# A change to a kernel

A Trainium2 kernel in Tile. Each change is traced through the code before it is run; then its result is given, and at the end why.

## The inputs

From the reference program:

~~~python
kernel_name = 'mk_decoder_preln_d4_seqx_r8_cc23e3'
~~~

The reference program's inputs, by name, type and shape:

~~~text
x: float32 [16, 100, 128]
ctx_768: float32 [16, 1444, 96]
mask_BxS_bf1: bool [16, 100]
mask_BxS2_bf1: bool [16, 1444]
L0_attn_ln_g: float32 [128]
L0_attn_ln_b: float32 [128]
L0_attn_w_qkv: float32 [384, 128]
L0_attn_b_qkv: float32 [384]
L0_attn_w_ent: float32 [1, 128]
L0_attn_b_ent: float32 [1]
L0_attn_w_out: float32 [128, 128]
L0_attn_b_out: float32 [128]
L0_xattn_Wq: float32 [128, 1024]
L0_xattn_Wk: float32 [96, 1024]
L0_xattn_Wv: float32 [96, 1024]
L0_xattn_Wo: float32 [1024, 128]
L0_xattn_bo: float32 [128]
L0_ffn_gate_w: float32 [128, 8]
L0_ffn_gate_b: float32 [8]
L0_ffn_w1: float32 [8, 128, 512]
L0_ffn_w3: float32 [8, 128, 512]
L0_ffn_w2: float32 [8, 512, 128]
L1_attn_w_attn: float32 [384, 128]
L1_attn_w_proj: float32 [128, 128]
L1_xattn_Wq: float32 [128, 128]
L1_xattn_bq: float32 [128]
L1_xattn_Wk: float32 [128, 96]
L1_xattn_bk: float32 [128]
L1_xattn_Wv: float32 [128, 96]
L1_xattn_bv: float32 [128]
L1_ffn_gate_w: float32 [16, 128]
L1_ffn_expert_bias: float32 [16]
L1_ffn_w1: float32 [16, 64, 128]
L1_ffn_b1: float32 [16, 64]
L1_ffn_w2: float32 [16, 128, 64]
L1_ffn_b2: float32 [16, 128]
L1_ffn_w3: float32 [16, 64, 128]
L1_ffn_b3: float32 [16, 64]
L1_ffn_sw1: float32 [128, 128]
L1_ffn_sb1: float32 [128]
L1_ffn_sw2: float32 [128, 128]
L1_ffn_sb2: float32 [128]
L1_ffn_sw3: float32 [128, 128]
L1_ffn_sb3: float32 [128]
L2_attn_q1_w: float32 [128, 128]
L2_attn_q2_w: float32 [128, 128]
L2_attn_k1_w: float32 [128, 128]
L2_attn_k2_w: float32 [128, 128]
L2_attn_v_w: float32 [256, 128]
L2_attn_c_w: float32 [128, 256]
L2_attn_subln_w: float32 [16]
L2_attn_lq1: float32 [8]
L2_attn_lk1: float32 [8]
L2_attn_lq2: float32 [8]
L2_attn_lk2: float32 [8]
L2_attn_bn_gamma: float32 [128]
L2_attn_bn_beta: float32 [128]
L2_xattn_wq: float32 [128, 128]
L2_xattn_bq: float32 [128]
L2_xattn_wk: float32 [96, 128]
L2_xattn_bk: float32 [128]
L2_xattn_wv: float32 [96, 128]
L2_xattn_bv: float32 [128]
L2_xattn_wo: float32 [128, 128]
L2_xattn_bo: float32 [128]
L2_ffn_router_w: float32 [8, 128]
L2_ffn_router_b: float32 [8]
L2_ffn_w1: float32 [8, 128, 512]
L2_ffn_b1: float32 [8, 512]
L2_ffn_w2: float32 [8, 512, 128]
L2_ffn_b2: float32 [8, 128]
L2_ffn_gamma: float32 [128]
L2_ffn_beta: float32 [128]
L3_attn_Wq: float32 [128, 128]
L3_attn_bq: float32 [128]
L3_attn_Wk: float32 [128, 128]
L3_attn_bk: float32 [128]
L3_attn_Wv: float32 [128, 128]
L3_attn_bv: float32 [128]
L3_attn_Wo: float32 [128, 128]
L3_attn_bo: float32 [128]
L3_xattn_Wq: float32 [128, 128]
L3_xattn_Wk: float32 [96, 128]
L3_xattn_Wv: float32 [96, 128]
L3_xattn_W_film_in: float32 [128, 256]
L3_xattn_b_film_in: float32 [256]
L3_xattn_W_film_out: float32 [128, 256]
L3_xattn_b_film_out: float32 [256]
L3_xattn_g_norm_in: float32 [128]
L3_xattn_b_norm_in: float32 [128]
L3_xattn_g_norm_out: float32 [128]
L3_xattn_b_norm_out: float32 [128]
L3_xattn_g_ffn: float32 [128]
L3_xattn_b_ffn: float32 [128]
L3_xattn_W1: float32 [128, 512]
L3_xattn_b1: float32 [512]
L3_xattn_W2: float32 [512, 128]
L3_xattn_b2: float32 [128]
L3_xattn_log_dt: float32 [128]
L3_xattn_A_re: float32 [128, 64]
L3_xattn_A_im: float32 [128, 64]
L3_xattn_C_re: float32 [128, 64]
L3_xattn_C_im: float32 [128, 64]
L3_xattn_D_skip: float32 [128]
L3_xattn_mod_gate: float32 []
L3_ffn_wg: float32 [8, 128]
L3_ffn_bg: float32 [8]
L3_ffn_Wgate: float32 [8, 512, 128]
L3_ffn_Wup: float32 [8, 512, 128]
L3_ffn_Wdown: float32 [8, 128, 512]
~~~

## The kernel

This version passes the check below. Parts that the changes do not touch are left out, as marked.

~~~python
import math
from contextlib import ExitStack
import numpy as np
import concourse.bass as bass
import concourse.tile as tile
from concourse import bass_utils, mybir
F32 = mybir.dt.float32
U8 = mybir.dt.uint8
AF = mybir.ActivationFunctionType
ALU = mybir.AluOpType
AX = mybir.AxisListType
PSUM = bass.MemoryType.PSUM
B, S, D = 16, 100, 128
NT = B * S
G4 = 4 * S
NG = B // 4
CK = 1444
CD = 96
CA = CD + 1
NCH = 12
CKP = NCH * 128
NH = 16
# ... lines 23 to 25 left out
def _pack(parts, axis):
    at, n = {}, 0
    for name, a in parts:
        at[name] = (n, a.shape[axis])
        n += a.shape[axis]
    return np.ascontiguousarray(np.concatenate([a for _, a in parts], axis=axis)), at
def _layout(i):
# ... lines 33 to 60 left out
    cols = [
# ... lines 62 to 71 left out
        ("log_dt", col(i["L3_xattn_log_dt"])), ("D", col(i["L3_xattn_D_skip"])),
# ... lines 73 to 75 left out
    arr["colv"], cat = _pack(cols, 1)
# ... lines 77 to 82 left out
    consts = [
        ("ident", (p == q)), ("hmask", p // 8 == np.arange(NH)[None, :]), ("tri", tri), ("tri3", tri3),
# ... lines 85 to 107 left out
    def cross(tag, wqT, wk, wv, nh, bq, wo):
        d = wqT.shape[0] // nh
        parts = [("q", heads(wqT, nh).reshape(d, -1)), ("k", heads(wk.T, nh).reshape(d, -1))]
        if bq is not None:
            parts.append(("bq", np.ascontiguousarray(bq.reshape(nh, d).T)))
        if wo is not None:
            parts += [("v", heads(wv.T, nh).reshape(d, -1)), ("o", heads(wo, nh).reshape(d, -1))]
        arr[tag], at = _pack(parts, 1)
        return at
# ... lines 117 to 126 left out
    hm, so = np.zeros((4, 32, 4), f), np.zeros((4, 32, 4, NH, 9), f)
    uk, uv = up(i["L2_xattn_wk"], i["L2_xattn_bk"]), up(i["L2_xattn_wv"], i["L2_xattn_bv"])
    for r in range(4):
        for a in range(4):
# ... lines 131 to 137 left out
            so[r, o + np.arange(9), a, h, np.arange(9)] = 1.0
    arr["l2x"], xat["l2x"] = _pack([
        ("q", qa.reshape(128, 256)), ("bq", qb.reshape(128, 2)), ("hm", hm.reshape(128, 4)),
        ("so", so.reshape(128, 576)), ("wo", i["L2_xattn_wo"])], 1)
# ... lines 142 to 157 left out
class Decoder:
    def __init__(self, tc, ctx, ins, at, out):
        self.tc, self.nc, self.ins, self.out = tc, tc.nc, ins, out
        self.rat, self.cat, self.kat, self.wat, self.xat = at
        nc = self.nc
        cp = self.cp = ctx.enter_context(tc.tile_pool(name="const", bufs=1))
        self.fw = ctx.enter_context(tc.tile_pool(name="fw", bufs=1))
        self.X = cp.tile([S, B, D], F32, name="X")
        nc.sync.dma_start(out=self.X, in_=ins["x"])
# ... lines 167 to 184 left out
        self.ident = self.k("ident")
        self.kern = None
        self.XN = cp.tile([S, B, D], F32, name="XN")
        self.XT = cp.tile([128, NT], F32, name="XT")
# ... lines 189 to 196 left out
    def c(self, n, j=0, w=1):
        a, _ = self.cat[n]
# ... lines 199 to 202 left out
    def w(self, n, lo=0, width=None):
        a, w = self.wat[n]
        return self.wts[:, a + lo : a + (w if width is None else lo + width)]
# ... lines 206 to 213 left out
        st = pool.tile([S, B, 6], F32, tag="ln_st", name="ln_st")
# ... lines 215 to 225 left out
    def turn(self, psp, src, dst, scale=None, bias=None):
        nc = self.nc
        for g in range(NG):
            ps = psp.tile([128, 512], F32, tag="ps", name="ps_turn")
            for j in range(4):
                nc.tensor.transpose(ps[:, j * S : (j + 1) * S], src[:, 4 * g + j, :], self.ident[:S, :S])
# ... lines 232 to 236 left out
    def add_rows(self, dst, row):
        self.nc.gpsimd.tensor_tensor(dst, dst, row.unsqueeze(1).to_broadcast([S, B, D]), ALU.add)
    def attn_scores(self, b, wp, psS, qT, kT, mask, mode):
# ... lines 240 to 248 left out
        for g in range(2):
            ps = psS.tile([128, 2, 512], F32, tag="s", name="ps_s")
# ... lines 251 to 266 left out
        mx = wp.tile([S, NH], F32, tag="mx", name="mx")
        nc.vector.tensor_reduce(mx, sc, AX.X, ALU.max)
        nc.gpsimd.tensor_tensor(sc, sc, mx.unsqueeze(2).to_broadcast([S, NH, S]), ALU.subtract)
# ... lines 270 to 274 left out
    def attn_pv(self, wp, psT, psO, sc, va, dv):
        nc = self.nc
        pt = wp.tile([S, NH, S], F32, tag="pt", name="pt")
        for g in range(4):
            ps = psT.tile([128, 512], F32, tag="ps", name="ps_pt")
            for j in range(4):
                nc.tensor.transpose(ps[:S, j * S : (j + 1) * S], sc[:, 4 * g + j, :], self.ident[:S, :S])
            self.copy(pt[:, 4 * g : 4 * g + 4, :].rearrange("p h k -> p (h k)"), ps[:S, :G4])
        po = psO.tile([128, 512], F32, tag="po", name="ps_pv")
        pv = po[:S, : NH * (dv + 1)].rearrange("p (h e) -> p h e", h=NH)
        for h in range(NH):
            nc.tensor.matmul(pv[:, h, :], lhsT=pt[:, h, :], rhs=va[:, h, :], start=True, stop=True)
# ... lines 287 to 289 left out
    def attn_out(self, b, wp, psT, psO, o, wo, scale):
        nc = self.nc
        n = o.shape[-1] // 128
        ps = psT.tile([128, 512], F32, tag="ps", name="ps_ot")
        for j in range(n):
            nc.tensor.transpose(ps[:, j * S : (j + 1) * S], o[:, j * 128 : (j + 1) * 128], self.ident[:S, :S])
        ot = wp.tile([128, 2 * S], F32, tag="ot", name="ot")
        nc.scalar.copy(ot[:, : n * S], ps[:, : n * S])
        pr = psO.tile([128, 512], F32, tag="po", name="ps_out")
        for j in range(n):
            nc.tensor.matmul(pr[:S, :128], lhsT=ot[:, j * S : (j + 1) * S], rhs=wo[:, j * 128 : (j + 1) * 128],
                             start=(j == 0), stop=(j == n - 1))
        nc.vector.scalar_tensor_tensor(self.X[:, b, :], pr[:S, :128], scale, self.X[:, b, :], ALU.mult, ALU.add)
# ... lines 303 to 305 left out
            ps = psp.tile([128, 512], F32, tag="ps", name="ps_proj")
# ... lines 307 to 314 left out
    def attn_pools(self, st):
        tc = self.tc
        wp = st.enter_context(tc.tile_pool(name="wp", bufs=2))
        w1 = st.enter_context(tc.tile_pool(name="w1", bufs=1))
        psS = st.enter_context(tc.tile_pool(name="psS", bufs=2, space=PSUM))
        psT = st.enter_context(tc.tile_pool(name="psT", bufs=2, space=PSUM))
        psO = st.enter_context(tc.tile_pool(name="psO", bufs=2, space=PSUM))
        return wp, w1, psS, psT, psO
    def l0_attn(self):
        nc = self.nc
        with ExitStack() as st:
            wp, w1, psS, psT, psO = self.attn_pools(st)
            self.ln(w1, self.X, self.XN, 1e-5)
            xn2 = w1.tile([S, B, D], F32, name="xn2")
            self.ln(w1, self.XN, xn2, 1e-6)
            self.turn(psT, xn2, self.XT, self.c("l0_g"), self.c("l0_b"))
            bo = w1.tile([S, D], F32, name="bo")
            nc.gpsimd.tensor_scalar(bo, self.r("l0_bo"), 0.1, None, ALU.mult)
            self.add_rows(self.X, bo)
            qT = w1.tile([128, NT], F32, name="qT")
            kT = w1.tile([128, NT], F32, name="kT")
            self.project(psT, self.w("l0_qkv", 0, 128), self.XT, qT, self.c("l0_bqk", 0), 10.0 / math.sqrt(8.0))
            self.project(psT, self.w("l0_qkv", 128, 128), self.XT, kT, self.c("l0_bqk", 1), 1.0)
# ... lines 338 to 341 left out
            for b in range(B):
                ps = psO.tile([128, 512], F32, tag="po", name="ps_v")
                nc.tensor.matmul(ps[:S, :129], lhsT=self.XT[:, b * S : (b + 1) * S], rhs=self.w("l0_qkv", 256, 129),
# ... lines 345 to 354 left out
            self.attn_loop(wp, psS, psT, psO, qT, kT, self.k("tri")[:S], "add", va, self.w("l0_out"), 0.1)
    def attn_loop(self, wp, psS, psT, psO, qT, kT, mask, mode, va, wo, scale):
        nc = self.nc
        nxt = self.attn_scores(0, wp, psS, qT, kT, mask, mode)
        for b in range(B):
            sc = nxt
            if b + 1 < B:
                nxt = self.attn_scores(b + 1, wp, psS, qT, kT, mask, mode)
            pv, rs = self.attn_pv(wp, psT, psO, sc, va[:, b], 8)
            o = wp.tile([S, NH, 8], F32, tag="o", name="o")
            nc.vector.tensor_tensor(o, pv[:, :, 0:8], rs.unsqueeze(2).to_broadcast([S, NH, 8]), ALU.mult)
            self.attn_out(b, wp, psT, psO, o.rearrange("p h e -> p (h e)"), wo, scale)
    def quant(self, w1, psO, src, n, name):
        nc = self.nc
        s = w1.tile([128, 1], F32, name=f"{name}_s")
        nc.vector.tensor_reduce(s, src, AX.X, ALU.add, apply_absolute_value=True)
        ones = w1.tile([128, 128], F32, tag="ones", name="ones")
        nc.vector.memset(ones, 1.0)
        ps = psO.tile([128, 512], F32, tag="po", name="ps_q")
# ... lines 374 to 385 left out
    def l1_attn(self):
        nc = self.nc
        with ExitStack() as st:
            wp, w1, psS, psT, psO = self.attn_pools(st)
            wq = self.quant(w1, psO, self.w("l1_qkv"), 384, "wq")
            wo = self.quant(w1, psO, self.w("l1_out"), 128, "wo")
            self.ln(w1, self.X, self.XN, 1e-5)
            self.turn(psT, self.XN, self.XT)
            qT = w1.tile([128, NT], F32, name="qT")
            kT = w1.tile([128, NT], F32, name="kT")
            self.project(psT, wq[:, 0:128], self.XT, qT, None, 1.0 / math.sqrt(8.0))
            self.project(psT, wq[:, 128:256], self.XT, kT, None, 1.0)
            va = w1.tile([S, B, NH, 9], F32, name="va")
            nc.gpsimd.memset(va[:, :, :, 8:9], 1.0)
            for b in range(B):
                ps = psO.tile([128, 512], F32, tag="po", name="ps_v")
                nc.tensor.matmul(ps[:S, :128], lhsT=self.XT[:, b * S : (b + 1) * S], rhs=wq[:, 256:384],
                                 start=True, stop=True)
                self.copy(va[:, b, :, 0:8], ps[:S, :128].rearrange("p (h e) -> p h e", h=NH))
            self.attn_loop(wp, psS, psT, psO, qT, kT, self.k("tri")[:S], "add", va, wo, 1.0)
    def l2_attn(self):
        nc = self.nc
        with ExitStack() as st:
            wp, w1, psS, psT, psO = self.attn_pools(st)
            self.ln(w1, self.X, self.XN, 1e-5)
            self.turn(psT, self.XN, self.XT)
            XT = self.XT
            bst = w1.tile([128, NG, 6], F32, name="bst")
            for g in range(NG):
                nc.vector.bn_stats(bst[:, g, :], XT[:, g * G4 : (g + 1) * G4])
# ... lines 416 to 422 left out
            for g in range(NG):
                v = XT[:, g * G4 : (g + 1) * G4]
# ... lines 425 to 427 left out
            for j in range(4):
                d = w1.tile([128, NT], F32, name=f"qk{j}")
                self.project(psT, self.w("l2_qk", 128 * j, 128), XT, d, None, 1.0 / math.sqrt(8.0) if j < 2 else 1.0)
# ... lines 431 to 433 left out
            for b in range(B):
                ps = psO.tile([128, 512], F32, tag="po", name="ps_v")
                nc.tensor.matmul(ps[:S, :256], lhsT=XT[:, b * S : (b + 1) * S], rhs=self.w("l2_v"),
# ... lines 437 to 439 left out
            for j in (1, 2):
                pr = w1.tile([S, 8], F32, name=f"lp{j}")
                nc.vector.tensor_tensor(pr, self.r(f"l2_lq{j}"), self.r(f"l2_lk{j}"), ALU.mult)
                sm = w1.tile([S, 1], F32, name=f"ls{j}")
                nc.vector.tensor_reduce(sm, pr, AX.X, ALU.add)
# ... lines 445 to 451 left out
            def scores(u):
                b, j = divmod(u, 2)
                return self.attn_scores(b, wp, psS, t[j], t[2 + j], None, "none")
            nxt = scores(0)
            for u in range(2 * B):
                b, j = divmod(u, 2)
# ... lines 458 to 460 left out
                pv, rs = self.attn_pv(wp, psT, psO, sc, va[:, b], 16)
                if j == 0:
                    y1 = wp.tile([S, NH, 16], F32, tag="y1", name="y1")
                    nc.vector.tensor_tensor(y1, pv[:, :, 0:16], rs.unsqueeze(2).to_broadcast([S, NH, 16]), ALU.mult)
                    continue
# ... lines 466 to 472 left out
                nc.vector.tensor_reduce(ss[:, b, :], sq, AX.X, ALU.add)
# ... lines 474 to 478 left out
            for b in range(B):
# ... lines 480 to 482 left out
                self.attn_out(b, wp, psT, psO, o.rearrange("p h e -> p (h e)"), self.w("l2_c"), 1.0)
    def l3_attn(self):
        nc = self.nc
        with ExitStack() as st:
            wp, w1, psS, psT, psO = self.attn_pools(st)
            self.ln(w1, self.X, self.XN, 1e-5)
            self.turn(psT, self.XN, self.XT)
            bo = w1.tile([S, D], F32, name="bo")
            nc.gpsimd.tensor_scalar(bo, self.r("l3_bo"), 0.5, None, ALU.mult)
            self.add_rows(self.X, bo)
# ... lines 493 to 497 left out
            for b in range(B):
                ps = psO.tile([128, 512], F32, tag="po", name="ps_v")
                nc.tensor.matmul(ps[:S, :384], lhsT=self.XT[:, b * S : (b + 1) * S], rhs=self.w("l3_qkv"),
# ... lines 501 to 504 left out
                for j in range(2):
                    sq = wp.tile([S, NH, 8], F32, tag="sq", name="sq")
                    nc.gpsimd.tensor_tensor(sq, qk[j][:, b], qk[j][:, b], ALU.mult)
                    nc.vector.tensor_reduce(ss[j][:, b, :], sq, AX.X, ALU.add)
            qkT = []
            for j in range(2):
# ... lines 511 to 521 left out
                self.turn(psT, qk[j].rearrange("p b h e -> p b (h e)"), d)
                qkT.append(d)
            self.attn_loop(wp, psS, psT, psO, qkT[0], qkT[1], self.k("tri3")[:S], "clip", va, self.w("l3_out"), 0.5)
    def xattn_weights(self, tag, nh, d, scale, xw, psA):
        nc, at = self.nc, self.xat[tag]
        raw = self.fw.tile([128, 12288], F32, tag="big", name=f"{tag}_raw")
# ... lines 528 to 530 left out
        for key, (a, w) in at.items():
# ... lines 532 to 535 left out
            ps = psA.tile([128, 512], F32, tag="ps", name="ps_w")
# ... lines 537 to 542 left out
            ps = psA.tile([128, 512], F32, tag="ps", name="ps_w")
# ... lines 544 to 550 left out
        wvo = xw.tile([CA, nh, D], F32, name=f"{tag}_wvo")
        for h0 in range(0, nh, 4):
            m = min(4, nh - h0)
            ps = psA.tile([128, 512], F32, tag="ps", name="ps_w")
            for j in range(m):
                nc.tensor.matmul(ps[:CA, j * D : (j + 1) * D], lhsT=v["v"][:, h0 + j, :], rhs=v["o"][:, h0 + j, :],
                                 start=True, stop=True)
            self.copy(wvo[:, h0 : h0 + m, :].rearrange("p h e -> p (h e)"), ps[:CA, : m * D])
        return wqk, cq, wvo
    def queries(self, b, nh, wqk, cq, wp, psA):
        nc = self.nc
        qk = wp.tile([CA, nh, S], F32, tag="qk", name="qk")
        for h0 in range(0, nh, 4):
            m = min(4, nh - h0)
            ps = psA.tile([128, 512], F32, tag="ps", name="ps_qk")
            for j in range(m):
                nc.tensor.matmul(ps[:CA, j * S : (j + 1) * S], lhsT=wqk[:, h0 + j, :],
                                 rhs=self.XT[:, b * S : (b + 1) * S], start=True, stop=True)
            nc.vector.tensor_tensor(
                qk[:, h0 : h0 + m, :], ps[:CA, : m * S].rearrange("p (h q) -> p h q", h=m),
                cq[:, h0 : h0 + m].unsqueeze(2).to_broadcast([CA, m, S]), ALU.add,
            )
        return qk
    def xattn(self, tag, nh, d, scale, bo, taps=False):
        nc, tc, ins = self.nc, self.tc, self.ins
        with ExitStack() as st:
            xw = st.enter_context(tc.tile_pool(name="xw", bufs=1))
            wp = st.enter_context(tc.tile_pool(name="wp", bufs=2))
            cx = st.enter_context(tc.tile_pool(name="cx", bufs=2))
            psS = st.enter_context(tc.tile_pool(name="psS", bufs=2, space=PSUM))
            psA = st.enter_context(tc.tile_pool(name="psA", bufs=2, space=PSUM))
# ... lines 582 to 590 left out
            self.ln(xw, self.X, self.XN, 1e-5)
            self.turn(psA, self.XN, self.XT)
            if bo is not None:
                self.add_rows(self.X, bo)
            R = nh * S
            units = [(b, r0, min(128, R - r0)) for b in range(B) for r0 in range(0, R, 128)]
            N = len(units)
            ctx, qks, sts, pts, tts = {}, {}, {}, {}, {}
            def fetch(b):
                ct = cx.tile([CA, CK], F32, tag="ct", name="ct")
                nc.sync.dma_start(out=ct[:CD], in_=ins["ctxT"][b, :CD])
                nc.sync.dma_start(out=ct[CD:CA], in_=ins["ctxT"][b, CD:CA])
                cn = cx.tile([128, NCH, CA], F32, tag="cn", name="cn", bufs=3)
                nc.sync.dma_start(out=cn, in_=ins["ctxn"][b])
                ctx[b] = ct, cn
            def scores(u):
                b, r0, nr = units[u]
                if r0 == 0:
                    if b + 1 < B:
                        fetch(b + 1)
                    qks[b] = self.queries(b, nh, wqk, cq, wp, psA)
                q = qks[b].rearrange("p h q -> p (h q)")[:, r0 : r0 + nr]
                ps = psS.tile([128, CKP], F32, tag="s", name="ps_s")
                for n0 in range(0, CK, 512):
                    n1 = min(n0 + 512, CK)
                    nc.tensor.matmul(ps[:nr, n0:n1], lhsT=q, rhs=ctx[b][0][:, n0:n1], start=True, stop=True)
                nm = wp.tile([128, 1], F32, tag="nm", name="nm")
                nc.vector.tensor_reduce(nm[:nr], ps[:nr, :CK], AX.X, ALU.max, negate=True)
                nc.scalar.activation(P[u % 2][:nr, :CK], ps[:nr, :CK], AF.Exp, bias=nm[:nr])
                sts[u] = ps
            def turned(u):
                b, r0, nr = units[u]
                ps = sts.pop(u)
                pt = wp.tile([128, NCH, 128], F32, tag="pt", name="pt")
                p3 = ps.rearrange("p (c q) -> p c q", c=NCH)
                for c in range(NCH):
                    nc.tensor.transpose(p3[:, c, :nr], P[u % 2][:nr, c * 128 : (c + 1) * 128], self.ident[:nr, :nr])
                for g in range(3):
                    o, s = pt[:, 4 * g : 4 * g + 4, :nr], p3[:, 4 * g : 4 * g + 4, :nr]
                    if g == 1:
                        nc.vector.tensor_copy(o, s)
                    else:
                        nc.scalar.copy(o, s)
                pts[u] = pt
            def summed(u):
                b, r0, nr = units[u]
                pt, cn = pts.pop(u), ctx[b][1]
                ps = psA.tile([128, 512], F32, tag="ps", name="ps_t")
                for c in range(NCH):
                    nc.tensor.matmul(ps[:nr, :CA], lhsT=pt[:, c, :nr], rhs=cn[:, c, :],
                                     start=(c == 0), stop=(c == NCH - 1))
                rs = wp.tile([128, 1], F32, tag="rs", name="rs")
                nc.vector.reciprocal(rs[:nr], ps[:nr, CD:CA])
                tn = wp.tile([128, CA], F32, tag="tn", name="tn")
                nc.vector.tensor_scalar(tn[:nr], ps[:nr, :CA], rs[:nr], None, ALU.mult)
                pq = psA.tile([128, 512], F32, tag="ps", name="ps_tt")
                nc.tensor.transpose(pq[:CA, :nr], tn[:nr, :], self.ident[:nr, :nr])
                if r0 == 0:
                    tts[b] = wp.tile([CA, R], F32, tag="tt", name="tt")
                tt = tts[b]
                nc.vector.tensor_copy(tt[:, r0 : r0 + nr], pq[:CA, :nr])
                if r0 + nr == R:
                    po = psA.tile([128, 512], F32, tag="ps", name="ps_o")
                    for h in range(nh):
                        nc.tensor.matmul(po[:S, :D], lhsT=tt[:, h * S : (h + 1) * S], rhs=wvo[:, h, :],
                                         start=(h == 0), stop=(h == nh - 1))
                    nc.vector.tensor_tensor(self.X[:, b, :], po[:S, :D], self.X[:, b, :], ALU.add)
            fetch(0)
            for u in range(N + 2):
                if u < N:
                    scores(u)
                if 1 <= u <= N:
                    turned(u - 1)
                if u >= 2:
                    summed(u - 2)
            if taps:
                self.s4d_kernel(*s4)
    def l2_xattn(self):
        nc, tc, ins = self.nc, self.tc, self.ins
        KC = 121
        keys = [(c, min(c + KC, CK)) for c in range(0, CK, KC)]
        NK, NB = len(keys), 3
        KW = 4 * KC
        wide = [(n, min(n + KW, CK)) for n in range(0, CK, KW)]
        NS, LEAD = 8 * NB, 4
        with ExitStack() as st:
# ... lines 677 to 684 stand in the diff
                t = xw.tile([rows, n], F32, name=f"{tag}_sb")
                nc.sync.dma_start(out=t, in_=ins[tag])
# ... lines 687 to 693 stand in the diff
                ct = cts[b] = cx.tile([CA, CK], F32, tag="ct", name="ct")
                nc.sync.dma_start(out=ct[:CD], in_=ins["ctxT"][b, :CD])
                nc.sync.dma_start(out=ct[CD:CA], in_=ins["ctxT"][b, CD:CA])
            fetch(0)
            fetch(1)
            self.ln(xw, self.X, self.XN, 1e-5)
            for g in range(NG):
                ps = psT.tile([128, 512], F32, tag="t", name="ps_turn")
                for j in range(4):
                    nc.tensor.transpose(ps[:, j * S : (j + 1) * S], self.XN[:, 4 * g + j, :], self.ident[:S, :S])
                self.copy(self.XT[:, g * G4 : (g + 1) * G4], ps[:, :G4])
            self.add_rows(self.X, self.r("l2x_bo"))
            O = psO.tile([128, 512], F32, name="ps_O")
            MX = []
            for j in range(2):
                t = xw.tile([S, 2, 128], F32, name=f"MX{j}")
                nc.gpsimd.memset(t, 0.0)
                MX.append(t)
            Ks, Vs, q0s, q1s = {}, {}, {}, {}
            def queries(b, name, mx=None):
# ... lines 714 to 723 stand in the diff
                    hm[:, :3].unsqueeze(2).to_broadcast([128, 3, S]), ALU.add, ALU.mult,
                )
                nc.vector.tensor_scalar(q[:, 3, :], ps[:, S : 2 * S], bq[:, 1:2], hm[:, 3:4], ALU.add, ALU.mult)
                return q
            def projections(b):
                if b >= 0:
                    ct = cts.pop(b)
                    V = Vs[b] = wp.tile([KC, NK, 256], F32, tag="V", name="V")
                    for c0 in range(0, NK, 2):
# ... lines 733 to 739 stand in the diff
                        else:
                            nc.vector.tensor_copy(V[:, c0, :], ps[:KC, :256])
                            nc.vector.tensor_copy(V[: n1 - n0, c0 + 1, :], ps[: n1 - n0, 256:])
                        yield
                    if b + 2 < B:
                        fetch(b + 2)
                b += 1
                if b == B:
                    return
                q0s[b] = queries(b, "q0")
                Ks[b] = []
                for n0, n1 in wide:
                    K = wp.tile([128, 2, KW], F32, tag="K", name="K", bufs=7)
# ... lines 753 to 759 stand in the diff
            pms = {}
            def maxima(b, i):
                if i == 0:
                    pms[b] = wp.tile([S, 4, 4, NB], F32, tag="pm", name="pm")
                q0, pm = q0s[b], pms[b]
# ... lines 765 to 788 stand in the diff
            def attend(b, i):
                c, half = i // 2, 1 - i % 2
                n0, n1 = keys[c]
                if i % 2 == 0:
                    pts[b, c] = wp.tile([KC, 4, G4], F32, tag="pt", name="pt", bufs=3)
                pt, K, at = pts[b, c], Ks[b][c // 4], KC * (c % 4)
                q1 = q1s[b].rearrange("p a q -> p (a q)")
                for j in range(2):
# ... lines 797 to 805 stand in the diff
            def after(b):
                os = wp.tile([128, G4], F32, tag="os", name="os", bufs=1)
                nc.scalar.copy(os, O[:, :G4])
# ... lines 809 to 815 stand in the diff
                nc.vector.reciprocal(rs, v[:, :, 8])
                o = wp.tile([S, NH, 8], F32, tag="o", name="o", bufs=1)
# ... lines 818 to 852 stand in the diff
        nc = self.nc
        ps = psM.tile([128, 512], F32, tag="ps", name="ps_lg")
        for b in range(B):
            nc.tensor.matmul(ps[:S, b * ne : (b + 1) * ne], lhsT=self.XT[:, b * S : (b + 1) * S], rhs=gw,
                             start=True, stop=True)
        lg = w1.tile([S, B, ne], F32, name="lg")
        src = ps[:S, : B * ne].rearrange("p (b e) -> p b e", e=ne)
        if bias is None:
            nc.vector.tensor_copy(lg, src)
        else:
            nc.vector.tensor_tensor(lg, src, bias.unsqueeze(1).to_broadcast([S, B, ne]), ALU.add)
        return lg
    def exps(self, lg, ne, w1):
        nc = self.nc
        mx = w1.tile([S, B], F32, name="g_mx")
        nc.vector.tensor_reduce(mx, lg, AX.X, ALU.max)
        e = w1.tile([S, B, ne], F32, name="g_e")
        nc.vector.tensor_tensor(e, lg, mx.unsqueeze(2).to_broadcast([S, B, ne]), ALU.subtract)
        nc.scalar.activation(e, e, AF.Exp)
        return e
    def share(self, v, ne, w1, name, eps=0.0):
        nc = self.nc
        sm = w1.tile([S, B], F32, name=f"{name}_sm")
        nc.vector.tensor_reduce(sm, v, AX.X, ALU.add)
        if eps:
            nc.vector.tensor_scalar(sm, sm, eps, None, ALU.add)
        rc = w1.tile([S, B], F32, name=f"{name}_rc")
        nc.vector.reciprocal(rc, sm)
        o = w1.tile([S, B, ne], F32, name=f"{name}_o")
        nc.vector.tensor_tensor(o, v, rc.unsqueeze(2).to_broadcast([S, B, ne]), ALU.mult)
        return o
    def top2(self, v, ne, w1):
        nc = self.nc
        rev = self.k("rev")[:S, 16 - ne : 16].unsqueeze(1).to_broadcast([S, B, ne])
        sel, cur = None, v
        for j in range(2):
            m = w1.tile([S, B], F32, name=f"t_m{j}")
            nc.vector.tensor_reduce(m, cur, AX.X, ALU.max)
            q = w1.tile([S, B, ne], F32, name=f"t_q{j}")
            nc.vector.tensor_tensor(q, cur, m.unsqueeze(2).to_broadcast([S, B, ne]), ALU.is_equal)
            nc.vector.tensor_tensor(q, q, rev, ALU.mult)
            i = w1.tile([S, B], F32, name=f"t_i{j}")
            nc.vector.tensor_reduce(i, q, AX.X, ALU.max)
            f = w1.tile([S, B, ne], F32, name=f"t_f{j}")
            nc.vector.tensor_tensor(f, q, i.unsqueeze(2).to_broadcast([S, B, ne]), ALU.is_equal)
            if j == 0:
                sel = f
                cur = w1.tile([S, B, ne], F32, name="t_cur")
                nc.vector.scalar_tensor_tensor(cur, f, -BIG, v, ALU.mult, ALU.add)
            else:
                nc.vector.tensor_tensor(sel, sel, f, ALU.add)
        return sel
    def ffn_pools(self, st):
        tc = self.tc
        w1 = st.enter_context(tc.tile_pool(name="w1", bufs=1))
        wp = st.enter_context(tc.tile_pool(name="wp", bufs=2))
        psG = st.enter_context(tc.tile_pool(name="psG", bufs=2, space=PSUM))
        psM = st.enter_context(tc.tile_pool(name="psM", bufs=2, space=PSUM))
        psO = st.enter_context(tc.tile_pool(name="psO", bufs=2, space=PSUM))
        return w1, wp, psG, psM, psO
    def big(self, name):
        t = self.fw.tile([128, 12288], F32, tag="big", name=f"{name}_sb")
        n = self.ins[name].shape[-1]
        for a in range(0, n, 4096):
            e = min(a + 4096, n)
            self.nc.sync.dma_start(out=t[:, a:e], in_=self.ins[name][:, a:e])
        return t
    def moe(self, wt, gw, bg, on_probs):
        nc = self.nc
        with ExitStack() as st:
            w1, wp, psG, psM, psO = self.ffn_pools(st)
            self.ln(w1, self.X, self.XN, 1e-5)
            self.turn(psM, self.XN, self.XT)
            lg = self.logits(gw, 8, bg, w1, psM)
            e = self.exps(lg, 8, w1)
            if on_probs:
                e = self.share(e, 8, w1, "pr")
                sel = self.top2(e, 8, w1)
            else:
                sel = self.top2(lg, 8, w1)
# ... lines 933 to 938 left out
            def down(g, ex, h):
# ... lines 940 to 944 left out
                for j in range(4):
                    b = 4 * g + j
                    nc.vector.scalar_tensor_tensor(self.X[:, b, :], po[:S, j, :], cmb[:, b, ex : ex + 1],
                                                   self.X[:, b, :], ALU.mult, ALU.add)
            for g in range(NG):
                xt = self.XT[:, g * G4 : (g + 1) * G4]
# ... lines 951 to 966 left out
    def l1_ffn(self, wt):
        nc = self.nc
        with ExitStack() as st:
            w1, wp, psG, psM, psO = self.ffn_pools(st)
            self.ln(w1, self.X, self.XN, 1e-5)
            self.turn(psM, self.XN, self.XT)
            self.add_rows(self.X, self.r("l1_sb2"))
# ... lines 974 to 981 left out
            for g in range(NG):
                ps = psM.tile([128, 512], F32, tag="ps", name="ps_gt")
                for j in range(4):
                    nc.tensor.transpose(ps[:16, j * S : (j + 1) * S], cmb[:, 4 * g + j, :], self.ident[:S, :S])
# ... lines 986 to 989 left out
            def down(g, h):
# ... lines 991 to 998 left out
                nc.vector.tensor_tensor(self.X[:, 4 * g : 4 * g + 4, :], po[:S], self.X[:, 4 * g : 4 * g + 4, :],
                                        ALU.add)
            for g in range(NG):
                cols = slice(g * G4, (g + 1) * G4)
                h = wp.tile([128, 9, G4], F32, tag="h", name="h")
                for c in range(9):
                    pg = psG.tile([128, 512], F32, tag="pg", name="pg")
                    pu = psG.tile([128, 512], F32, tag="pu", name="pu")
                    nc.tensor.matmul(pg[:, :G4], lhsT=wa[:, c * 128 : (c + 1) * 128], rhs=self.XT[:, cols],
                                     start=True, stop=True)
                    nc.tensor.matmul(pu[:, :G4], lhsT=wb[:, c * 128 : (c + 1) * 128], rhs=self.XT[:, cols],
# ... lines 1010 to 1013 left out
                    if c < 8:
                        pb = psM.tile([128, 512], F32, tag="ps", name="ps_gb")
                        nc.tensor.matmul(pb[:, :G4], lhsT=sel8[:, c, :], rhs=gT[:, cols], start=True, stop=True)
                        nc.vector.tensor_tensor(h[:, c, :], pb[:, :G4], h[:, c, :], ALU.mult)
                down(g, h)
    def l2_ffn(self):
        nc = self.nc
        with ExitStack() as st:
            w1, wp, psG, psM, psO = self.ffn_pools(st)
            self.ln(w1, self.X, self.XN, 1e-5)
            self.turn(psM, self.XN, self.XT)
            self.add_rows(self.XN, self.r("l2_b2"))
            for g in range(NG):
                h = wp.tile([128, 4, G4], F32, tag="h", name="h")
                for c in range(4):
                    pg = psG.tile([128, 512], F32, tag="pg", name="pg")
                    nc.tensor.matmul(pg[:, :G4], lhsT=self.w("l2_w1", c * 128, 128),
                                     rhs=self.XT[:, g * G4 : (g + 1) * G4], start=True, stop=True)
# ... lines 1032 to 1039 left out
            z = w1.tile([S, B, D], F32, name="z")
            self.ln(w1, self.XN, z, 1e-5)
            self.add_affine(z, "l2_gamma", "l2_beta")
    def add_affine(self, z, g, b):
        nc = self.nc
        self.add_rows(self.X, self.r(b))
        for j in range(NG):
            v = z[:, 4 * j : 4 * j + 4, :]
            nc.vector.tensor_tensor(v, v, self.r(g).unsqueeze(1).to_broadcast([S, 4, D]), ALU.mult)
            x = self.X[:, 4 * j : 4 * j + 4, :]
            nc.vector.tensor_tensor(x, x, v, ALU.add)
    def s4d_pools(self, st):
        self.kern = self.cp.tile([128, S], F32, name="kern")
        return (st.enter_context(self.tc.tile_pool(name="s4", bufs=1)),
                st.enter_context(self.tc.tile_pool(name="s4w", bufs=2)))
    def s4d_kernel(self, p, pw):
        nc, kern = self.nc, self.kern
        V, NS = nc.vector, 64
        t = lambda n: p.tile([128, NS], F32, name=n)
        are, aim = self.c("A_re", 0, NS), self.c("A_im", 0, NS)
        cre, cim = self.c("C_re", 0, NS), self.c("C_im", 0, NS)
# ... lines 1061 to 1087 left out
        half = p.tile([128, 1], F32, name="half")
        V.memset(half, math.pi / 2.0)
# ... lines 1090 to 1092 left out
        nc.scalar.activation(cs, ab, AF.Sin, scale=-0.5, bias=half)
# ... lines 1094 to 1097 left out
        bt = p.tile([128, 10, 2, NS], F32, name="bt")
        gt = p.tile([128, 10, 2, NS], F32, name="gt")
# ... lines 1100 to 1107 left out
        def cmul(o, x, y, n):
            u = [pw.tile([128, 4, NS], F32, tag=f"cm{j}", name=f"cm{j}")[:, :n, :] for j in range(4)]
# ... lines 1110 to 1115 left out
        def at(x, i, n):
            return x[:, i : i + n, 0, :], x[:, i : i + n, 1, :]
        def all_of(v, n):
            return tuple(w.to_broadcast([128, n, NS]) for w in v)
        one = lambda x: x.unsqueeze(1)
        nm = p.tile([128, 1, 2, NS], F32, name="nm")
        cmul(at(nm, 0, 1), (one(cre), one(cim)), (one(z1), one(zi)), 1)
# ... lines 1123 to 1127 left out
        inv = p.tile([128, 1, 2, NS], F32, name="inv")
        V.tensor_tensor(inv[:, 0, 0, :], are, ia, ALU.mult)
        V.scalar_tensor_tensor(inv[:, 0, 1, :], aim, -1.0, ia, ALU.mult, ALU.mult)
        cmul(at(gt, 0, 1), at(nm, 0, 1), at(inv, 0, 1), 1)
        pwr = p.tile([128, 6, 2, NS], F32, name="pwr")
        sq = lambda o, x: cmul(at(pwr, o, 1), x, x, 1)
        sq(0, at(bt, 1, 1))
        cmul(at(bt, 2, 2), at(bt, 0, 2), all_of(at(pwr, 0, 1), 2), 2)
        sq(1, at(pwr, 0, 1))
        cmul(at(bt, 4, 4), at(bt, 0, 4), all_of(at(pwr, 1, 1), 4), 4)
        sq(2, at(pwr, 1, 1))
        cmul(at(bt, 8, 2), at(bt, 0, 2), all_of(at(pwr, 2, 1), 2), 2)
        cmul(at(pwr, 3, 1), at(bt, 9, 1), at(bt, 1, 1), 1)
        cmul(at(gt, 1, 1), at(gt, 0, 1), at(pwr, 3, 1), 1)
        sq(4, at(pwr, 3, 1))
        cmul(at(gt, 2, 2), at(gt, 0, 2), all_of(at(pwr, 4, 1), 2), 2)
        sq(5, at(pwr, 4, 1))
        cmul(at(gt, 4, 4), at(gt, 0, 4), all_of(at(pwr, 5, 1), 4), 4)
        sq(0, at(pwr, 5, 1))
        cmul(at(gt, 8, 2), at(gt, 0, 2), all_of(at(pwr, 0, 1), 2), 2)
        V.tensor_scalar(gt[:, :, 0, :], gt[:, :, 0, :], 2.0, None, ALU.mult)
        V.tensor_scalar(gt[:, :, 1, :], gt[:, :, 1, :], -2.0, None, ALU.mult)
        for i in range(10):
            pr = pw.tile([128, 10, 2 * NS], F32, tag="pr", name="pr")
            g = gt[:, i].rearrange("p r n -> p (r n)").unsqueeze(1).to_broadcast([128, 10, 2 * NS])
            nc.gpsimd.tensor_tensor(pr, bt.rearrange("p j r n -> p j (r n)"), g, ALU.mult)
            V.tensor_reduce(kern[:, 10 * i : 10 * i + 10], pr, AX.X, ALU.add)
    def l3_xattn(self):
        nc, tc, ins = self.nc, self.tc, self.ins
        with ExitStack() as outer:
            lp = outer.enter_context(tc.tile_pool(name="lp", bufs=1))
# ... lines 1159 to 1163 left out
            with ExitStack() as st:
                xw = st.enter_context(tc.tile_pool(name="xw", bufs=1))
                wp = st.enter_context(tc.tile_pool(name="wp", bufs=2))
                cx = st.enter_context(tc.tile_pool(name="cx", bufs=2))
                psS = st.enter_context(tc.tile_pool(name="psS", bufs=2, space=PSUM))
                psA = st.enter_context(tc.tile_pool(name="psA", bufs=2, space=PSUM))
                wqk, cq, _ = self.xattn_weights("l3x", 4, 32, 1.0 / math.sqrt(32.0), xw, psA)
                nc.vector.memset(cq[CD:CA, :], 1.0)
                self.ln(xw, self.X, self.XN, 1e-5)
                self.turn(psA, self.XN, self.XT)
                tm4 = xw.tile([S, B], F32, name="tm4")
                nc.vector.tensor_scalar(tm4, self.tm, 0.25, None, ALU.mult)
                AM = []
# ... lines 1177 to 1181 left out
                def fetch(b):
                    ct = cx.tile([CA, CK], F32, tag="ct", name="ct")
                    nc.sync.dma_start(out=ct[:CD], in_=ins["ctxT"][b, :CD])
                    vm = cx.tile([CA, CK], U8, tag="vm", name="vm")
                    nc.sync.dma_start(out=vm[CD:CA], in_=ins["vmask"][b : b + 1])
                    nc.gpsimd.tensor_scalar(ct[CD:CA], vm[CD:CA], -1.0, BIG, ALU.add, ALU.mult)
                    cn = cx.tile([128, NCH, CA], F32, tag="cn", name="cn", bufs=3)
                    nc.sync.dma_start(out=cn, in_=ins["ctxn"][b])
                    ctx[b] = ct, cn
                def head(b, h, qk):
                    ct, am = ctx[b][0], AM[b % 2]
                    ps = psS.tile([128, CKP], F32, tag="s", name="ps_s")
                    for n0 in range(0, CK, 512):
                        n1 = min(n0 + 512, CK)
                        nc.tensor.matmul(ps[:S, n0:n1], lhsT=qk[:, h, :], rhs=ct[:, n0:n1], start=True, stop=True)
                    s = ps[:S, :CK]
                    wk = wp.tile([S, CK], F32, tag="wk", name="wk")
                    m8 = wp.tile([S, 4, 8], F32, tag="m8", name="m8")
                    cur = s
                    for j in range(4):
                        nc.vector.max(m8[:, j, :], cur)
                        nc.vector.match_replace(wk, m8[:, j, :], cur, MARK)
                        cur = wk
# ... lines 1205 to 1209 left out
                    nc.vector.scalar_tensor_tensor(ex, wk, MARK, ex, ALU.is_equal, ALU.mult, accum_out=sm)
# ... lines 1211 to 1219 left out
                def mean(b):
                    am, cn = AM[b % 2], ctx[b][1]
                    ps = psS.tile([128, CKP], F32, tag="s", name="ps_am")
                    p3 = ps.rearrange("p (c q) -> p c q", c=NCH)
                    for c in range(NCH):
                        nc.tensor.transpose(p3[:, c, :S], am[:, c * 128 : (c + 1) * 128], self.ident[:S, :S])
                    pt = wp.tile([128, NCH, S], F32, tag="pt", name="pt", bufs=1)
                    for g in range(3):
                        nc.scalar.copy(pt[:, 4 * g : 4 * g + 4, :], p3[:, 4 * g : 4 * g + 4, :S])
                    pc = psA.tile([128, 512], F32, tag="ps", name="ps_c")
                    for c in range(NCH):
                        nc.tensor.matmul(pc[:CD, :S], lhsT=cn[:, c, :CD], rhs=pt[:, c, :],
# ... lines 1232 to 1234 left out
                    pd = psA.tile([128, 512], F32, tag="ps", name="ps_ct")
# ... lines 1236 to 1238 left out
                for b in range(B):
                    if b + 1 < B:
                        fetch(b + 1)
                    qk = self.queries(b, 4, wqk, cq, wp, psA)
# ... lines 1243 to 1247 left out
            with ExitStack() as st:
                w1, wp, psG, psM, psO = self.ffn_pools(st)
                fl = lambda a: a.rearrange("p b t -> p (b t)")
                x0 = w1.tile([S, B, D], F32, name="x0")
# ... lines 1252 to 1255 left out
                a, _ = self.rat["mg"]
                nc.sync.dma_start(out=mg, in_=ins["rowv"][:, a : a + 1].to_broadcast([128, 1]))
                def film(wname, bname, v):
# ... lines 1259 to 1261 left out
                    for g in range(NG):
                        cols = slice(g * G4, (g + 1) * G4)
                        m = []
                        for j, tg in enumerate(("pg", "pu")):
                            ps = psG.tile([128, 512], F32, tag=tg, name="ps_f")
                            nc.tensor.matmul(ps[:, :G4], lhsT=self.w(wname, 128 * j, 128), rhs=CT[:, cols],
# ... lines 1268 to 1271 left out
                        nc.gpsimd.tensor_tensor(v[:, cols], v[:, cols], m[0], ALU.mult)
                        nc.gpsimd.tensor_tensor(v[:, cols], v[:, cols], m[1], ALU.add)
                film("l3x_fi", "fi", fl(x1))
                k0 = w1.tile([128, 1], F32, name="k0")
                nc.vector.tensor_tensor(k0, kern[:, 0:1], self.c("D"), ALU.add)
# ... lines 1277 to 1283 left out
                for g in range(NG):
                    ps = psM.tile([128, 512], F32, tag="ps", name="ps_y")
                    for j in range(4):
                        nc.tensor.transpose(ps[:S, j * D : (j + 1) * D], y[:, 4 * g + j, :], self.ident)
# ... lines 1288 to 1290 left out
                self.turn(psM, x0, self.XT, self.c("g_ffn"), self.c("b_ffn"))
                self.add_rows(xt, self.r("l3x_b2"))
                for g in range(NG):
                    h = wp.tile([128, 4, G4], F32, tag="h", name="h")
                    for c in range(4):
                        pg = psG.tile([128, 512], F32, tag="pg", name="pg")
                        nc.tensor.matmul(pg[:, :G4], lhsT=self.w("l3x_w1", c * 128, 128),
                                         rhs=self.XT[:, g * G4 : (g + 1) * G4], start=True, stop=True)
# ... lines 1299 to 1308 left out
    def run(self, layers):
# ... lines 1310 to 1333 left out
        for g in range(NG):
            b = slice(4 * g, 4 * g + 4)
            self.nc.sync.dma_start(out=self.out[:, b, :], in_=self.X[:, b, :])
def build(arrays, at, layers=range(12)):
# ... lines 1338 to 1343 left out
    out = nc.dram_tensor("out_x", (S, B, D), F32, kind="ExternalOutput").ap()
    with tile.TileContext(nc) as tc, ExitStack() as ctx:
        Decoder(tc, ctx, ins, at, out).run(layers)
    return nc
def kernel(**inputs):
    arrays, *at = _layout(inputs)
    nc = build(arrays, at)
    r = bass_utils.run_bass_kernel_spmd(nc, [{f"in_{n}": a for n, a in arrays.items()}], core_ids=[0])
    return np.ascontiguousarray(r.results[0]["out_x"].transpose(1, 0, 2))
~~~

## The check

Each version is built for the chip and then run in the instruction-level simulator with its race detector on. The run must end, and the outputs must be finite and agree with the reference within bounds. A version can fail by a data race, a semaphore race, a deadlock, NaN or inf, wrong values, a read of memory that it has not written, or a refusal by the build. The simulator fills memory that was never written with NaN and refuses most reads of bytes that still belong to an earlier tile. Tile gives a tile its slot at its first write; tiles of one tag take their slots in the order in which the code first writes them, while other ready work may be reordered; a deadlock over slots is found when the kernel is built.

## Change 1, to the kernel above

~~~diff
--- before.py
+++ after.py
@@ -677,8 +677,8 @@
             xw = st.enter_context(tc.tile_pool(name="xw", bufs=1))
             wp = st.enter_context(tc.tile_pool(name="wp", bufs=2))
             cx = st.enter_context(tc.tile_pool(name="cx", bufs=2))
-            psS = st.enter_context(tc.tile_pool(name="psS", bufs=2, space=PSUM))
-            psT = st.enter_context(tc.tile_pool(name="psT", bufs=2, space=PSUM))
+            psS = st.enter_context(tc.tile_pool(name="psS", bufs=3, space=PSUM))
+            psT = st.enter_context(tc.tile_pool(name="psT", bufs=3, space=PSUM))
             psO = st.enter_context(tc.tile_pool(name="psO", bufs=1, space=PSUM))
             def weights(tag, rows):
                 n = ins[tag].shape[-1]
@@ -687,7 +687,7 @@
                 return lambda k: t[:, self.xat[tag][k][0] : sum(self.xat[tag][k])]
             w, wk = weights("l2x", 128), weights("l2xk", CA)
             hm, bq = w("hm"), w("bq")
-            two = lambda name: psS.tile([128, 2, 512], F32, tag="s", name=name)
+            mm = lambda *a, **k: tc.keep_in_program_order(nc.tensor.matmul(*a, **k))
             one = lambda name: psO.tile([128, 512], F32, tag="o", name=name)
             cts = {}
             def fetch(b):
@@ -714,10 +714,10 @@
                 ps = one("ps_q")
                 for k in range(2):
                     o = ps[:, k * S : (k + 1) * S]
-                    nc.tensor.matmul(o, lhsT=w("q")[:, 128 * k : 128 * k + 128], rhs=self.XT[:, b * S : (b + 1) * S],
+                    mm(o, lhsT=w("q")[:, 128 * k : 128 * k + 128], rhs=self.XT[:, b * S : (b + 1) * S],
                                      start=True, stop=mx is None)
                     if mx is not None:
-                        nc.tensor.matmul(o, lhsT=mx[:, k, :], rhs=self.ident[:S, :S], start=False, stop=True)
+                        mm(o, lhsT=mx[:, k, :], rhs=self.ident[:S, :S], start=False, stop=True)
                 q = wp.tile([128, 4, S], F32, tag=name, name=name)
                 nc.vector.scalar_tensor_tensor(
                     q[:, :3, :], ps[:, :S].unsqueeze(1).to_broadcast([128, 3, S]), bq[:, 0:1],
@@ -733,7 +733,7 @@
                         ps = one("ps_v")
                         for c in (c0, c0 + 1):
                             n0, n1 = keys[c]
-                            nc.tensor.matmul(ps[: n1 - n0, 256 * (c - c0) : 256 * (c - c0) + 256], lhsT=ct[:, n0:n1],
+                            mm(ps[: n1 - n0, 256 * (c - c0) : 256 * (c - c0) + 256], lhsT=ct[:, n0:n1],
                                              rhs=wk("v"), start=True, stop=True)
                         if n1 - n0 == KC:
                             nc.vector.tensor_copy(V[:, c0 : c0 + 2, :].rearrange("p c e -> p (c e)"), ps[:KC])
@@ -753,7 +753,7 @@
                     Ks[b].append(K)
                     for k in range(2):
                         ps = one("ps_k")
-                        nc.tensor.matmul(ps[:, : n1 - n0], lhsT=wk("k")[:, 128 * k : 128 * k + 128], rhs=cts[b][:, n0:n1],
+                        mm(ps[:, : n1 - n0], lhsT=wk("k")[:, 128 * k : 128 * k + 128], rhs=cts[b][:, n0:n1],
                                          start=True, stop=True)
                         nc.scalar.copy(K[:, k, : n1 - n0], ps[:, : n1 - n0])
                         yield
@@ -765,24 +765,23 @@
                 (n, a), half = divmod(i // 2, 4), i % 2
                 K = Ks[b][n]
                 n0, n1 = wide[n]
-                ps = two("ps_s")
                 for j in range(2):
                     r = 64 * half + 32 * j
-                    nc.tensor.matmul(ps[:S, j, : n1 - n0], lhsT=q0[r : r + 32, a, :],
-                                     rhs=K[r : r + 32, a // 3, : n1 - n0], start=True, stop=True)
-                nc.vector.tensor_reduce(pm[:, a, 2 * half : 2 * half + 2, n], ps[:S, :, : n1 - n0], AX.X, ALU.max)
+                    ps = psS.tile([128, 512], F32, tag="s", name="ps_s")
+                    mm(ps[:S, : n1 - n0], lhsT=q0[r : r + 32, a, :], rhs=K[r : r + 32, a // 3, : n1 - n0], start=True, stop=True)
+                    nc.vector.tensor_reduce(pm[:, a, r // 32, n : n + 1], ps[:S, : n1 - n0], AX.X, ALU.max)
+                    yield
                 if i < NS - 1:
                     return
                 mx = MX[b % 2].rearrange("p k (r e) -> p k r e", r=4)
                 nc.vector.tensor_reduce(mx[:, 0, :, 8:27:9], pm[:, :3].rearrange("p a r n -> p r a n"), AX.X, ALU.max, negate=True)
                 nc.vector.tensor_reduce(mx[:, 1, :, 8:9], pm[:, 3:4].rearrange("p a r n -> p r a n"), AX.X, ALU.max, negate=True)
-                q1s[b] = queries(b, "q1", MX[b % 2])
             blocks = (slice(0, 300), slice(300, 400))
             def values(b, c, pt):
                 n, V = keys[c][1] - keys[c][0], Vs[b]
                 for k, cols in enumerate(blocks):
                     for r in range(0, 128, 32):
-                        nc.tensor.matmul(O[r : r + 32, cols], lhsT=V[:n, c, 128 * k + r : 128 * k + r + 32],
+                        mm(O[r : r + 32, cols], lhsT=V[:n, c, 128 * k + r : 128 * k + r + 32],
                                          rhs=pt[:n, r // 32, cols], start=(c == 0 and k == 0), stop=(c == NK - 1),
                                          skip_group_check=True)
             done, pts = [], {}
@@ -797,9 +796,10 @@
                     r = 64 * half + 32 * j
                     ps = psT.tile([128, 512], F32, tag="t", name="ps_st")
                     for k, cols in enumerate(blocks):
-                        nc.tensor.matmul(ps[: n1 - n0, cols], lhsT=K[r : r + 32, k, at : at + n1 - n0], rhs=q1[r : r + 32, cols],
+                        mm(ps[: n1 - n0, cols], lhsT=K[r : r + 32, k, at : at + n1 - n0], rhs=q1[r : r + 32, cols],
                                          start=True, stop=True)
                     nc.scalar.activation(pt[: n1 - n0, r // 32, :], ps[: n1 - n0, :G4], AF.Exp)
+                    yield
                 if i % 2:
                     done.append((b, c))
             outs = []
@@ -809,7 +809,7 @@
                 yield
                 ps = one("ps_o")
                 for a in range(4):
-                    nc.tensor.matmul(ps[:S, :144], lhsT=os[:, a * S : (a + 1) * S], rhs=w("so")[:, 144 * a : 144 * a + 144],
+                    mm(ps[:S, :144], lhsT=os[:, a * S : (a + 1) * S], rhs=w("so")[:, 144 * a : 144 * a + 144],
                                      start=(a == 0), stop=(a == 3))
                 v = ps[:S, :144].rearrange("p (h e) -> p h e", h=NH)
                 rs = wp.tile([S, NH], F32, tag="rs", name="rs")
@@ -818,35 +818,36 @@
                 nc.vector.tensor_tensor(o, v[:, :, 0:8], rs.unsqueeze(2).to_broadcast([S, NH, 8]), ALU.mult)
                 yield
                 pt = one("ps_ot")
-                nc.tensor.transpose(pt[:, :S], o.rearrange("p h e -> p (h e)"), self.ident[:S, :S])
+                tc.keep_in_program_order(nc.tensor.transpose(pt[:, :S], o.rearrange("p h e -> p (h e)"), self.ident[:S, :S]))
                 ot = wp.tile([128, S], F32, tag="ot", name="ot", bufs=1)
                 nc.scalar.copy(ot, pt[:, :S])
                 yield
                 pr = one("ps_out")
-                nc.tensor.matmul(pr[:S, :D], lhsT=ot, rhs=w("wo"), start=True, stop=True)
+                mm(pr[:S, :D], lhsT=ot, rhs=w("wo"), start=True, stop=True)
                 nc.vector.tensor_tensor(self.X[:, b, :], pr[:S, :D], self.X[:, b, :], ALU.add)
             for _ in projections(-1):
                 pass
             proj = fin = iter(())
             for g in range(NS * B + NS + LEAD + 1):
-                if g < NS * B:
-                    b, i = divmod(g, NS)
-                    if i == 0:
-                        proj = projections(b)
-                    maxima(b, i)
+                b, i = divmod(g, NS)
                 k = g - NS - LEAD
-                if 0 <= k < NS * B:
-                    attend(*divmod(k, NS))
-                if len(done) > 1 or (done and k >= NS * B):
+                if b < B and i == LEAD + 3:
+                    proj = projections(b)
+                if b > 0 and i == 1 and b <= B:
+                    q1s[b - 1] = queries(b - 1, "q1", MX[(b - 1) % 2])
+                steps = [maxima(b, i) if b < B else iter(()), attend(*divmod(k, NS)) if 0 <= k < NS * B else iter(())]
+                for _ in range(3):
+                    for x in steps:
+                        next(x, None)
+                if i % 2:
+                    next(proj, None)
+                    continue
+                if done:
                     b, c = done.pop(0)
                     values(b, c, pts.pop((b, c)))
                     if c == NK - 1:
                         fin = after(b)
-                        next(fin)
-                if g % 2:
-                    next(proj, None)
-                else:
-                    next(fin, None)
+                next(fin, None)
             for _ in fin:
                 pass
     def logits(self, gw, ne, bias, w1, psM):
~~~

### Trace

1. The hunks in order.
   - Pools: psS and psT go from 2 to 3 buffers. psO stays at 1.
   - `two` goes, and `mm` wraps matmuls in `tc.keep_in_program_order`.
   - `queries`, V and K projections: matmuls become `mm`.
   - `maxima`: one [128, 512] tile and one reduce per row quadrant, with a `yield` after each. The q1 call leaves it.
   - `values`, `attend`, `after`: wrapped matmuls and transpose. `attend` gains a `yield`.
   - Main loop: `projections(b)` starts at i == 7, q1 is made at i == 1 of the next batch, `values` runs on even trips, and the two generators are stepped three times in turn.

2. PSUM space. Before: psS 2 tiles of 2 banks = 4, psT 2, psO one bank each for tag "o" and tile O = 2, total 8. After: 3 + 3 + 2 = 8. All 8 banks are used and none beyond.

3. Is `two` still called? Its only call, `ps = two("ps_s")`, is removed. The printed function with its hunks has no other.

4. `maxima` bounds. NB = 3, NS = 24, KW = 484. i = 0 gives n = 0, a = 0, r = 0 and 32. i = 13 gives i//2 = 6, n = 1, a = 2, half = 1, r = 64 and 96. i = 23 gives n = 2, a = 3, r = 64 and 96, with width 1444 - 968 = 476. The reduce takes [S, width] to `pm[:, a, r // 32, n : n + 1]`, which is [S, 1]. Over 24 trips all 4 x 4 x 3 entries are written. The third `next` at i = 23 runs the MX reductions. Two yields and a finish make exactly three calls, so nothing is cut off.

5. Could two row tiles write one bank at once? The Trainium skill's PSUM page says different row tiles in one bank × quadrant collide. The scores at r = 0, 32, 64 take three different psS tiles. r = 96 takes the first slot again, and its write must wait for that tile's release by its VectorE reduce, so the r = 0 matmul has finished. In `attend` both column blocks of a tile use the same r, and each r has its own psT tile. `values` contracts over up to 121 rows from partition 0, so it varies only the column tile. No collision appears.

6. Are K and q0 ready? NK = 12, so `projections(b)` has 6 V yields and then 3 x 2 K yields, 12 in all. Calls come at odd i from 7 to 23 (9 calls), then i = 1, 3, 5 of the next batch (3 calls), 12 before `proj` is replaced at i = 7. Call 7, at i = 19, does `fetch(b + 2)`, q0 of b+1 and the first half of K0. K0 ends at 21. K1 is done at 23 and 1, K2 at 3 and 5. `maxima` needs K0 at 0, K1 at 8 and K2 at 16. Batch 0 is served in full by `projections(-1)`. The ordering holds, with K2 11 trips ahead.

7. Does `cts.pop(b)` come too early for K? K of b last reads `cts[b]` at i = 5, and the pop is at i = 7. `fetch(b + 2)` takes the slot of ct b (2 buffers) at i = 19, after the sixth V block at i = 17. No reader of the old ct follows in the code, so the DMA can wait without a cycle.

8. K slots, 7 buffers, reuse seven tiles later. K(b,0) gives way to K(b+2,1) at i = 23 of b+1. Its last read is attend(b,7), at i = 11 of b+1. K(b,1) gives way to K(b+2,2) at i = 3 of b+2, with its last read at i = 19 of b+1. K(b,2) gives way to K(b+3,0) at i = 19 of b+2, with its last read at i = 3 of b+2. Each reader is issued before the overwriter.

9. Is q1 made before use? MX(b) is written at i = 23 of b, q1(b) is made at i = 1 of b+1, and attend(b,0) runs at i = 4 of b+1. attend(b,23) runs at i = 3 of b+2, after q1(b+1) was made, so two are live and there are 2 buffers. q1(b+2) comes at i = 1 of b+3. At b = 16, i = 1, the condition `b <= B` makes q1 of batch 15. MX alternates, and its next writer comes two batches later.

10. V and pt. attend(0,1) is at g = 29 and appends (0,0). The test at g = 30 (i = 6) pops it. V(0) was finished at g = 17. V(b+2) is first written at i = 7 of b+2, while values(b,11) runs at i = 4 of b+2, so 2 buffers suffice. For pt, an even trip starts the tile of c+1 before `values` of c, so 2 of 3 are live. k and g share parity since 28 is even: one append per odd trip and one pop per even trip, so `done` never grows.

11. O. `values` of c = 11 is followed on the same trip by `fin = after(b)` and `next(fin, None)`, which issues the copy `os`. The start flag of the next batch is issued two trips later and waits for that copy. `start` at k = 0 clears each quadrant's bits once, then the cols 300:400 block overwrites on clear bits. `after` needs four calls, at i = 4, 6, 8, 10, and ends before the next batch's.

12. The end. The last g is 384 + 24 + 4 = 412. k = 383 falls at g = 411 and appends (15,11). g = 412 is even (i = 4) and runs `values` and `after`, and the closing loop drains `fin`. `projections(15)` returns once b = 16, and `next(proj, None)` absorbs it.

13. Could the kept order close a slot cycle? Tag "o" has one buffer. Each use (q0, q1, V, K, ps_o, ps_ot, ps_out) has its matmuls and its evacuation issued before the next `one`. The ordered chain on TensorE is the code order, and every slot wait found in steps 5 to 11 points backwards in it. The body of `tc.keep_in_program_order` is not shown, nor is its tolerance of a transpose. The Trainium skill does not say.

14. Weighing. No printed access lacks an earlier writer, a slot or a bank. The riskiest new access is the reuse of a psS bank by another row tile, closed by the reduce of each `ps` right after its `mm`. The remaining doubt is the ordering helper. The forecast is a pass.

Verdict before the run: it passes the check (chance of passing: 85 in 100).

### Result

The version passed the check. It also gave the right result on a Trainium2 chip.

## Why change 1 passed

A near version deadlocked:

~~~text
DeadlockException: Deadlock detected!
Tile l3f_sb_32434 (needed by I-32435, InstDMACopy from kernel.py::919) is waiting for a slot of tag 'big' of pool 'fw' (bufs=1); all of that tag's slots are held by l3x_raw_29319.
Tile ct_20050 (needed by I-20051, InstDMACopy from kernel.py::695) is waiting for a slot of tag 'ct' (without tag= or offset=, a tile's tag is its name) of pool 'cx' (bufs=2); all of that tag's slots are held by ct_19193, ct_19521.
Tile V_19784 (needed by I-19788, InstTensorCopy from kernel.py::739) is waiting for a slot of tag 'V' (without tag= or offset=, a tile's tag is its name) of pool 'wp' (bufs=2); all of that tag's slots are held by V_19095, V_19306.
[cut]
~~~

From that version to this one:

~~~diff
--- before.py
+++ after.py
@@ -832,5 +832,5 @@
                 b, i = divmod(g, NS)
                 k = g - NS - LEAD
-                if b < B and i == 0:
+                if b < B and i == LEAD + 3:
                     proj = projections(b)
                 if b > 0 and i == 1 and b <= B:
~~~

The easiest place to break was the V slot. Tag "V" has two buffers, so the first `nc.vector.tensor_copy(V[...` of batch b waits until the last `values` matmul of batch b-2. That matmul is issued at i = 4 of batch b: k = 24(b-2)+23 appends (b-2, 11) at i = 3, and the next even trip pops it.

`if b < B and i == LEAD + 3:` starts `projections(b)` at i = 7, after that matmul, so the wait points backwards.

The near version started it at i = 0. For b = 2 the first V copy came at i = 1 and needed the slot of batch 0. At i = 3 the next `one("ps_v")` matmul needed the single "o" bank, which that unfinished copy still had to read. `mm` keeps TensorE in code order, so the `values` matmul at i = 4, which would free V, stood behind it. The message names V_19784 waiting with V_19095 and V_19306 holding both slots. The "o" link is likely, since the printed part does not name it. The waits for `ct` and `big` are likely consequences.

The rule comes from the code and the message: under a kept order, a slot's last reader on that engine must precede anything on that engine that waits for the slot, directly or through another tile's slot. The kernel before change 1 also started at i = 0. There the TensorE order was not kept, so `values` could likely be scheduled ahead.

The trace in hindsight. The forecast was right. Step 10 decided it: V(b+2) is first written at i = 7, after values(b, 11) at i = 4. Step 13 joined this to the kept TensorE order and the single "o" buffer. Step 13 rested on the unseen body of `tc.keep_in_program_order`. Step 11 counted four calls of `after`, which the three printed `yield` lines bear out. The result settles the helper's tolerance of a transpose and the absence of a slot cycle. The trace named step 5's bank reuse as the riskiest access, yet the near run shows that the V slot, with three trips to spare here, is the wait that an earlier start closes into a cycle. No second fault was named.

To carry over. When a change pins matmuls to program order, list for each rotating tile the trip of its last reader and the trip of the next tile's first write, and check that the reader is issued first, following stalls through any single-buffer PSUM tag.
